# A change to a kernel

A Trainium2 kernel in Tile for eight cores. Each change is traced through the code before it is run; then its result is given, and at the end why.

## The inputs

From the reference program:

~~~python
kernel_name = 'mk_sandwich_d1_jaxref_r8_e8132b'
~~~

The reference program's inputs, by name, type and shape, before any split over the cores:

~~~text
L0_attn_hidden_states: bfloat16 [2, 512, 512]
L0_attn_in_proj_w: bfloat16 [18560, 512]
L0_attn_conv_w: bfloat16 [10240, 1, 4]
L0_attn_conv_b: bfloat16 [10240]
L0_attn_dt_bias: bfloat16 [128]
L0_attn_A_log: bfloat16 [128]
L0_attn_D: bfloat16 [128]
L0_attn_norm_w: bfloat16 [8192]
L0_attn_out_proj_w: bfloat16 [512, 8192]
L0_ffn_base_W: bfloat16 [512, 512]
L0_ffn_gate_W: bfloat16 [28, 512]
L0_ffn_lora_A: bfloat16 [28, 8, 512]
L0_ffn_lora_B: bfloat16 [28, 512, 8]
~~~

## The kernel

This version passes the check below.

~~~python
import concourse.bass as bass
import concourse.tile as tile
from concourse import mybir
ALL = ("core_a", "core_b", "hbm")
BF = mybir.dt.bfloat16
F32 = mybir.dt.float32
U32 = mybir.dt.uint32
AF = mybir.ActivationFunctionType
OP = mybir.AluOpType
GROUPS = [list(range(8))]
def input_shard_spec():
    return {
        "L0_attn_dt_bias": (ALL,),
        "L0_attn_A_log": (ALL,),
        "L0_attn_D": (ALL,),
        "L0_attn_norm_w": (ALL,),
        "L0_attn_out_proj_w": (None, ALL),
    }
def kernel(tc: tile.TileContext, ins: dict, outs: list) -> None:
    nc = tc.nc
    out = outs[0]
    x_in = ins["L0_attn_hidden_states"]
    W = ins["L0_attn_in_proj_w"]
    conv_w = ins["L0_attn_conv_w"]
    conv_b = ins["L0_attn_conv_b"]
    V, S, G, T, Y = nc.vector, nc.scalar, nc.gpsimd, nc.tensor, nc.sync
    EPS = 1e-5
    PE_CONV = {(0, 6), (0, 7), (0, 8), (0, 9), (1, 7), (1, 8), (1, 9)}
    ET = mybir.EngineType
    RS512 = 512.0 ** -0.5
    with (
        tc.sbuf_pool(name="const", bufs=1) as cp,
        tc.sbuf_pool(name="work", bufs=2) as wp,
        tc.sbuf_pool(name="w1", bufs=1) as w1,
        tc.sbuf_pool(name="w3", bufs=3) as w3,
        tc.sbuf_pool(name="w4", bufs=4) as w4,
        tc.psum_pool(name="psA", bufs=8) as psA,
        tc.manual_schedule(engines={ET.PE, ET.Activation, ET.DVE, ET.Pool}),
    ):
        pid = Y.partition_id()
        xt = [cp.tile([128, 4, 512], BF, name=f"xt{b}") for b in range(2)]
        def load_x(b, t0, n):
            S.dma_start(
                out=xt[b][:, t0 : t0 + n, :],
                in_=x_in[b, 128 * t0 : 128 * (t0 + n), :].rearrange("(t p) f -> p t f", p=128),
            )
        alog_bf = cp.tile([128, 16], BF, name="alog_bf")
        dtb_bf = cp.tile([128, 16], BF, name="dtb_bf")
        load_x(0, 0, 2)
        load_x(0, 2, 2)
        S.dma_start(out=alog_bf[:], in_=ins["L0_attn_A_log"][:].partition_broadcast(128))
        load_x(1, 0, 2)
        load_x(1, 2, 2)
        S.dma_start(out=dtb_bf[:], in_=ins["L0_attn_dt_bias"][:].partition_broadcast(128))
        WTdt = cp.tile([128, 4, 16], BF, name="WTdt")
        WTbc = cp.tile([128, 4, 256], BF, name="WTbc")
        WTx = cp.tile([128, 4, 1024], BF, name="WTx")
        WTg = cp.tile([128, 4, 1024], BF, name="WTg")
        def load_wg(q):
            Y.dma_start_transpose(
                out=WTg[:, :, 256 * q : 256 * q + 256],
                in_=W[bass.ds(pid * 1024 + 256 * q, 256), :],
            )
        load_wg(0)
        load_wg(1)
        load_wg(2)
        load_wg(3)
        Y.dma_start_transpose(out=WTbc[:, :, 0:128], in_=W[bass.ds(pid * 128 + 16384, 128), :])
        Y.dma_start_transpose(out=WTbc[:, :, 128:256], in_=W[bass.ds(pid * 128 + 17408, 128), :])
        Y.dma_start_transpose(out=WTdt[:], in_=W[bass.ds(pid * 16 + 18432, 16), :])
        cw_bf = cp.tile([128, 10, 4], BF, name="cw_bf")
        cb_bf = cp.tile([128, 10], BF, name="cb_bf")
        Y.dma_start(out=cw_bf[:, 8, :], in_=conv_w[bass.ds(pid * 128 + 8192, 128), 0, :])
        Y.dma_start(out=cw_bf[:, 9, :], in_=conv_w[bass.ds(pid * 128 + 9216, 128), 0, :])
        Y.dma_start(
            out=cw_bf[:, 0:8, :],
            in_=conv_w[bass.ds(pid * 1024, 1024), 0, :].rearrange("(c p) k -> p c k", p=128),
        )
        with nc.allow_non_contiguous_dma(reason="small per-channel vectors"):
            Y.dma_start(out=cb_bf[:, 8:9], in_=conv_b[bass.ds(pid * 128 + 8192, 128)].unsqueeze(1))
            Y.dma_start(out=cb_bf[:, 9:10], in_=conv_b[bass.ds(pid * 128 + 9216, 128)].unsqueeze(1))
            Y.dma_start(
                out=cb_bf[:, 0:8],
                in_=conv_b[bass.ds(pid * 1024, 1024)].rearrange("(c p) -> p c", p=128),
            )
        for q in range(4):
            Y.dma_start_transpose(
                out=WTx[:, :, 256 * q : 256 * q + 256],
                in_=W[bass.ds(pid * 1024 + (8192 + 256 * q), 256), :],
            )
        ones = cp.tile([128, 128], BF, name="ones")
        ident = cp.tile([128, 128], BF, name="ident")
        Um = cp.tile([128, 128], BF, name="Um")
        SL = cp.tile([128, 128], BF, name="SL")
        V.memset(ones[:], 1.0)
        mhalf = cp.tile([128, 4], F32, name="mhalf")
        V.memset(mhalf[:], -0.5)
        one_c = cp.tile([128, 1], F32, name="one_c")
        V.memset(one_c[:], 1.0)
        G.affine_select(out=ident[:], in_=ones[:], pattern=[[1, 128]], base=0, channel_multiplier=-1,
                        compare_op=OP.is_equal, fill=0.0)
        def rpow(dst, ms_ap, eps):
            p, n = dst.shape[0], dst.shape[1]
            tmp = wp.tile([128, 4], F32, name="rs_tmp", tag="rs_tmp")
            G.tensor_scalar(out=tmp[:p, 0:n], in0=ms_ap, scalar1=eps, scalar2=None, op0=OP.add)
            G.tensor_tensor(out=dst, in0=tmp[:p, 0:n], in1=mhalf[:p, 0:n], op=OP.pow)
        xT = [cp.tile([128, 4, 512], BF, name=f"xT{b}") for b in range(2)]
        ln_mv, ln_rs = {}, {}
        def ln_stats(b, ts):
            mv = cp.tile([128, len(ts), 2], F32, name=f"ln_mv{b}{ts[0]}")
            rs = cp.tile([128, len(ts)], F32, name=f"ln_rs{b}{ts[0]}")
            for u, t in enumerate(ts):
                st = wp.tile([128, 6], F32, name="ln_st", tag="ln_st")
                V.bn_stats(out=st[:], in_=xt[b][:, t, :])
                V.bn_aggr(out=mv[:, u, :], in_=st[:])
                ln_mv[b, t], ln_rs[b, t] = mv[:, u, :], rs[:, u : u + 1]
            rpow(rs[:], mv[:, :, 1], EPS)
        xh_t = {}
        def ln_norm(b, t):
            xh = wp.tile([128, 512], BF, name="xh", tag="xh")
            V.tensor_scalar(out=xh[:], in0=xt[b][:, t, :], scalar1=ln_mv[b, t][:, 0:1], scalar2=ln_rs[b, t],
                            op0=OP.subtract, op1=OP.mult)
            xh_t[b, t] = xh
        def ln_T(b, t, dve_evac=False):
            xh = xh_t[b, t]
            ps = psA.tile([128, 4, 128], BF, name="ps_xT", tag="A")
            for k in range(4):
                T.transpose(ps[:, k, :], xh[:, 128 * k : 128 * k + 128], ident[:])
            if dve_evac:
                V.tensor_copy(out=xT[b][:, :, 128 * t : 128 * t + 128], in_=ps[:])
            else:
                S.activation(xT[b][:, :, 128 * t : 128 * t + 128], ps[:], AF.Copy)
        cw = cp.tile([128, 10, 4], F32, name="cw")
        cb = cp.tile([128, 10], F32, name="cb")
        dtb = cp.tile([128, 16], F32, name="dtb")
        negA = cp.tile([128, 16], F32, name="negA")
        D_f = cp.tile([128, 8], F32, name="D_f")
        nw = cp.tile([128, 8], F32, name="nw")
        D_bf = cp.tile([128, 8], BF, name="D_bf")
        nw_bf = cp.tile([128, 8], BF, name="nw_bf")
        diag = {}
        for ct in range(6, 10):
            diag[ct] = cp.tile([128, 4, 128], BF, name=f"diag{ct}")
        def make_diag(ct):
            G.affine_select(out=diag[ct][:], in_=cw[:, ct, :].unsqueeze(2).to_broadcast([128, 4, 128]),
                            pattern=[[0, 4], [1, 128]], base=0, channel_multiplier=-1, compare_op=OP.is_equal, fill=0.0)
        z = w1.tile([128, 8, 16], F32, name="dt_z")
        nz = w1.tile([128, 8, 16], F32, name="dt_nz")
        dtl = w1.tile([128, 8, 16], F32, name="dt_l")
        dt = cp.tile([128, 8, 16], F32, name="dt")
        dtA = cp.tile([128, 8, 16], BF, name="dtA")
        ea = cp.tile([128, 3, 8, 16], F32, name="ea")
        wd = cp.tile([128, 8, 16], F32, name="wd")
        nUm = cp.tile([128, 128], BF, name="nUm")
        lsp = cp.tile([128, 2, 128], BF, name="lsp")
        sp = cp.tile([128, 3, 2, 128], BF, name="sp")
        rsd = w1.tile([128, 2, 128], F32, name="rsd")
        eaT = cp.tile([128, 128], BF, name="eaT")
        d_q = tc.dram_tile([16, 3, 8, 128], BF, name="d_q")
        d_c = tc.dram_tile([3, 128, 128], BF, name="d_c")
        d_e = tc.dram_tile([8, 2048], BF, name="d_e")
        FLOOR, BIG = -16.0, -29952.0
        dtAc = cp.tile([128, 128], BF, name="dtAc")
        Ll = cp.tile([128, 2, 8, 128], BF, name="Ll")
        Lr = cp.tile([128, 8, 4, 128], BF, name="Lr")
        hsel = cp.tile([128, 2], BF, name="hsel")
        rsel = cp.tile([128, 1], F32, name="rsel")
        def l_sel():
            idr = ident[:].rearrange("p (g r) -> p g r", r=32)
            with nc.allow_low_precision("sums of one 1 and zeros"):
                V.tensor_reduce(out=hsel[:], in_=idr[:, :, 4:10].rearrange("p g (c a) -> p c g a", c=2), op=OP.add,
                                axis=mybir.AxisListType.XY)
                V.tensor_reduce(out=rsel[:], in_=idr[:, :, 0:3], op=OP.add, axis=mybir.AxisListType.XY)
        def l_init():
            for g in range(4):
                r = slice(32 * g, 32 * g + 32)
                G.affine_select(out=Ll[r, 0, 0, :], in_=ones[r, :], pattern=[[1, 128]], base=54,
                                channel_multiplier=-6, compare_op=OP.is_ge, fill=0.0)
                G.affine_select(out=Ll[r, 0, 0, :], in_=Ll[r, 0, 0, :], pattern=[[-1, 128]], base=-49,
                                channel_multiplier=6, compare_op=OP.is_ge, fill=0.0)
                G.affine_select(out=Lr[r, 0, 0:2, :], in_=hsel[r, :].unsqueeze(2).to_broadcast([32, 2, 128]),
                                pattern=[[0, 2], [1, 128]], base=54, channel_multiplier=-6, compare_op=OP.is_ge,
                                fill=BIG)
        def l_rep1():
            V.tensor_scalar(out=Ll[:, 1, 0, :], in0=Ll[:, 0, 0, :], scalar1=rsel[:], scalar2=None, op0=OP.add)
            V.tensor_copy(out=Ll[:, 0, :, :], in_=Ll[:, 1, 0:1, :].to_broadcast([128, 8, 128]))
            V.tensor_copy(out=Ll[:, 1, 1:8, :], in_=Ll[:, 0, 1:8, :])
        def l_rep2():
            V.tensor_copy(out=Lr[:, 0, 2:4, :], in_=Lr[:, 0, 0:2, :])
            V.tensor_copy(out=Lr[:, 1:8, :, :], in_=Lr[:, 0:1, :, :].to_broadcast([128, 7, 4, 128]))
        def l_splits():
            V.tensor_copy(out=sp[:, 0, :, :], in_=psq_t[0][:, 0:2, :])
            V.tensor_tensor(out=rsd[:], in0=psq_t[0][:, 0:2, :], in1=sp[:, 0, :, :], op=OP.subtract)
            G.tensor_copy(out=sp[:, 1, :, :], in_=rsd[:])
            G.tensor_tensor(out=sp[:, 2, :, :], in0=rsd[:], in1=sp[:, 1, :, :], op=OP.subtract)
        def l_out():
            Y.dma_start(out=d_e.rearrange("t (h i) -> (t h) i", i=128), in_=eaT[:])
            Y.dma_start(out=d_c.rearrange("k p i -> p k i"), in_=sp[:, :, 0, :])
            for k in range(3):
                Y.dma_start(out=d_q[:, k, :, :].rearrange("h t j -> t h j"), in_=sp[:, k, 1, :])
        def l_in():
            for g in range(4):
                Y.dma_start(
                    out=Lr[32 * g : 32 * g + 3, 1:8, :, :].rearrange("k t h i -> k t (h i)"),
                    in_=d_c.rearrange("k (t g h) i -> g k t (h i)", g=4, h=4)[g, :, 1:8, :],
                )
                for u in range(2):
                    Y.dma_start(out=Ll[32 * g + 4 : 32 * g + 10, u, :, :].rearrange("r t j -> r (t j)"),
                                in_=d_q[4 * g + 2 * u : 4 * g + 2 * u + 2, :, :, :].rearrange("h k t j -> (h k) (t j)"))
        psq_t = {}
        def dt_mm():
            ps = psA.tile([128, 8, 16], F32, name="ps_dt", tag="A")
            for b in range(2):
                for t in range(4):
                    for k in range(4):
                        T.matmul(ps[:, 4 * b + t, :], lhsT=xT[b][:, k, 128 * t : 128 * t + 128], rhs=WTdt[:, k, :],
                                 start=(k == 0), stop=(k == 3))
            V.tensor_tensor(out=z[:], in0=ps[:], in1=dtb[:].unsqueeze(1).to_broadcast([128, 8, 16]), op=OP.add)
            V.scalar_tensor_tensor(out=nz[:], in0=z[:], scalar=-1.0, in1=z[:], op0=OP.mult, op1=OP.min)
        def dt_softplus():
            S.activation(nz[:], nz[:], AF.Exp)
            S.activation(dtl[:], nz[:], AF.Ln, bias=one_c[:])
        def dt_decay():
            V.scalar_tensor_tensor(out=dt[:], in0=z[:], scalar=0.0, in1=dtl[:], op0=OP.max, op1=OP.add)
            V.tensor_tensor(out=dtA[:], in0=dt[:], in1=negA[:].unsqueeze(1).to_broadcast([128, 8, 16]), op=OP.mult)
            V.tensor_scalar(out=nz[:], in0=dt[:], scalar1=1e-30, scalar2=None, op0=OP.max)
            S.activation(dtl[:], nz[:], AF.Ln)
            dl = dtl[:].rearrange("p a b -> p (a b)")
            G.tensor_copy(out=lsp[:, 0, :], in_=dl)
            G.tensor_tensor(out=lsp[:, 1, :], in0=dl, in1=lsp[:, 0, :], op=OP.subtract)
            V.tensor_scalar(out=dtAc[:], in0=dtA[:].rearrange("p a b -> p (a b)"), scalar1=FLOOR, scalar2=None,
                            op0=OP.max)
        def dt_cs():
            ps2 = psA.tile([128, 3, 128], F32, name="ps_cs", tag="A")
            for i, m in enumerate((Um, ones, SL)):
                T.matmul(ps2[:, i, :], lhsT=m[:], rhs=dtA[:].rearrange("p a b -> p (a b)"), start=True, stop=True)
            S.activation(ea[:].rearrange("p a b c -> p a (b c)"), ps2[:], AF.Exp)
            V.tensor_tensor(out=wd[:], in0=ea[:, 2, :, :], in1=dt[:], op=OP.mult)
            psq = psA.tile([128, 3, 128], F32, name="ps_q", tag="A")
            T.matmul(psq[:, 2, :], lhsT=dtA[:].rearrange("p a b -> p (a b)"), rhs=Um[:], start=True, stop=True)
            T.matmul(psq[:, 0, :], lhsT=dtAc[:], rhs=Um[:], start=True, stop=True)
            T.matmul(psq[:, 1, :], lhsT=dtAc[:], rhs=nUm[:], start=True, stop=False)
            T.matmul(psq[:, 1, :], lhsT=lsp[:, 0, :], rhs=ident[:], start=False, stop=False)
            T.matmul(psq[:, 1, :], lhsT=lsp[:, 1, :], rhs=ident[:], start=False, stop=True)
            S.activation(eaT[:], psq[:, 2, :], AF.Exp)
            psq_t[0] = psq
        xcm = [cp.tile([128, 10, 512], BF, name=f"xcm{b}") for b in range(2)]
        xtok = [cp.tile([128, 4, 1024], BF, name=f"xtok{b}") for b in range(2)]
        btok = [cp.tile([128, 4, 128], BF, name=f"btok{b}") for b in range(2)]
        NX = 4
        xraw = [cp.tile([128, 4 + 512], BF, name=f"xraw{i}") for i in range(NX)]
        for i in range(NX):
            V.memset(xraw[i][:, 0:4], 0.0)
        cnt = [0]
        pend = []
        def flush(n=0):
            while len(pend) > n:
                pend.pop(0)()
        def x_done(b, ct):
            if ct < 8:
                Y.dma_start_transpose(out=xtok[b][:, :, 128 * ct : 128 * ct + 128], in_=xcm[b][:, ct, :])
            elif ct == 8:
                Y.dma_start_transpose(out=btok[b][:], in_=xcm[b][:, 8, :])
        def proj_ct(b, ct, dve_first=False, dve_evac=False):
            ps = psA.tile([128, 512], F32, name="ps_x", tag="A")
            for k in range(4):
                w = WTx[:, k, 128 * ct : 128 * ct + 128] if ct < 8 else WTbc[:, k, 128 * (ct - 8) : 128 * (ct - 7)]
                T.matmul(ps[:], lhsT=w, rhs=xT[b][:, k, :], start=(k == 0), stop=(k == 3))
            if (b, ct) in PE_CONV:
                xr = xraw[cnt[0] % NX]
                cnt[0] += 1
                if dve_evac:
                    V.tensor_copy(out=xr[:, 4:], in_=ps[:])
                else:
                    S.activation(xr[:, 4:], ps[:], AF.Copy)
                def second():
                    ps2 = psA.tile([128, 512], F32, name="ps_c", tag="A")
                    for k in range(4):
                        T.matmul(ps2[:], lhsT=diag[ct][:, k, :], rhs=xr[:, 1 + k : 513 + k], start=(k == 0),
                                 stop=(k == 3))
                    S.activation(xcm[b][:, ct, :], ps2[:], AF.Silu, bias=cb[:, ct : ct + 1])
                    x_done(b, ct)
            else:
                acc = w4.tile([128, 512], F32, name="cacc", tag="cacc")
                if dve_first:
                    V.tensor_scalar(out=acc[:], in0=ps[:], scalar1=cw[:, ct, 3:4], scalar2=cb[:, ct : ct + 1],
                                    op0=OP.mult, op1=OP.add)
                else:
                    S.activation(acc[:], ps[:], AF.Identity, bias=cb[:, ct : ct + 1], scale=cw[:, ct, 3:4])
                for k in (2, 1, 0):
                    s = 3 - k
                    V.scalar_tensor_tensor(out=acc[:, s:], in0=ps[:, : 512 - s], scalar=cw[:, ct, k : k + 1],
                                           in1=acc[:, s:], op0=OP.mult, op1=OP.add)
                def second():
                    S.activation(xcm[b][:, ct, :], acc[:], AF.Silu)
                    x_done(b, ct)
            pend.append(second)
        gt = [cp.tile([128, 4, 1024], BF, name=f"gt{b}") for b in range(2)]
        def proj_gate(b, t, h):
            ps = psA.tile([128, 512], F32, name="ps_g", tag="A")
            for k in range(4):
                T.matmul(ps[:], lhsT=xT[b][:, k, 128 * t : 128 * t + 128], rhs=WTg[:, k, 512 * h : 512 * h + 512],
                         start=(k == 0), stop=(k == 3))
            S.activation(gt[b][:, t, 512 * h : 512 * h + 512], ps[:], AF.Silu)
        diagD = cp.tile([128, 8, 128], BF, name="diagD")
        WoT = cp.tile([128, 8, 512], BF, name="WoT")
        part = xT
        Rt, xdt, GTmt, Mt, yst, vt, vTt, rrt, zt, dect, state, Lt = ({} for _ in range(12))
        bt = lambda i: (i // 4, i % 4)
        def make_R(i):
            b, t = bt(i)
            Rt[i] = wp.tile([128, 16, 128], BF, name="R", tag="M")
            G.affine_select(out=Rt[i][:], in_=dtA[:, i, :].unsqueeze(2).to_broadcast([128, 16, 128]),
                            pattern=[[0, 16], [1, 128]], base=0, channel_multiplier=-1, compare_op=OP.is_ge, fill=0.0)
        def xv(i):
            b, t = bt(i)
            return xtok[b][:, t, :].rearrange("p (h d) -> p h d", d=64)
        def make_xd(i, eng):
            xdt[i] = w3.tile([128, 16, 64], BF, name="xd", tag="xd")
            eng.tensor_tensor(out=xdt[i][:], in0=xv(i), in1=wd[:, i, :].unsqueeze(2).to_broadcast([128, 16, 64]),
                              op=OP.mult)
        def make_xs(i, eng):
            eng.tensor_tensor(out=xv(i), in0=xv(i), in1=dt[:, i, :].unsqueeze(2).to_broadcast([128, 16, 64]),
                              op=OP.mult)
        def make_dec(i):
            b, t = bt(i)
            if t in (1, 2):
                dect[i] = w1.tile([128, 1024], BF, name="dec", tag="dec")
                for h in range(2):
                    hs = slice(512 * h, 512 * h + 512)
                    G.tensor_tensor(out=dect[i][:, hs].rearrange("p (h d) -> p h d", d=64),
                                    in0=state[i - 1][:, hs].rearrange("p (h d) -> p h d", d=64),
                                    in1=ea[:, 1, i, 8 * h : 8 * h + 8].unsqueeze(2).to_broadcast([128, 8, 64]),
                                    op=OP.mult)
        def do_GT(i):
            b, t = bt(i)
            tok = slice(128 * t, 128 * t + 128)
            ps = psA.tile([128, 128], F32, name="ps_G", tag="A")
            T.matmul(ps[:], lhsT=xcm[b][:, 8, tok], rhs=xcm[b][:, 9, tok], start=True, stop=True)
            GTmt[i] = wp.tile([128, 128], BF, name="GTm", tag="GTm")
            V.tensor_tensor(out=GTmt[i][:], in0=ps[:], in1=Um[:], op=OP.mult)
            Mt[i] = wp.tile([128, 16, 128], BF, name="M", tag="M")
        def do_L0(i, q):
            ps = psA.tile([128, 4, 128], F32, name="ps_L", tag="A")
            T.matmul(ps[:], lhsT=SL[:], rhs=Rt[i][:, 4 * q : 4 * q + 4, :], start=True, stop=True)
            Lt[i, q] = ps
        def do_L(i):
            for g in range(4):
                Lt[i, g] = psA.tile([128, 4, 128], F32, name="ps_L", tag="A")
            for u in range(2):
                for g in range(4):
                    r = slice(32 * g, 32 * g + 32)
                    T.matmul(Lt[i, g][:, 2 * u : 2 * u + 2, :], lhsT=Ll[r, u, i, :], rhs=Lr[r, i, 2 * u : 2 * u + 2, :],
                             start=True, stop=True, tile_position=(32 * g, 0))
        Ls = {}
        def do_E(i, q):
            if i < 2:
                if q == 0:
                    both = wp.tile([128, 16, 128], BF, name="L0", tag="CE")
                    Ls[i, 0], Ls[i, 1] = both[:, 0:8, :], both[:, 8:16, :]
            elif q % 2 == 0:
                Ls[i, q // 2] = wp.tile([128, 8, 128], BF, name="L", tag="L")[:]
            d = 4 * (q % 2)
            S.activation(Ls[i, q // 2][:, d : d + 4, :], Lt[i, q][:], AF.Exp)
        def do_M(i, j):
            src = Ls[i, j]
            V.tensor_tensor(out=Mt[i][:, 8 * j : 8 * j + 8, :], in0=src,
                            in1=GTmt[i][:].unsqueeze(1).to_broadcast([128, 8, 128]), op=OP.mult)
        eaB, CEt = {}, {}
        def load_eaB(i):
            k = len(eaB) % 2
            eaB[i] = WTg[:, :, 512 * k : 512 * k + 512]
            Y.dma_start(out=eaB[i], in_=d_e[i, :].rearrange("(q c) -> q c", q=4).partition_broadcast(128))
        def do_CE(i, lo, hi, eng):
            b, t = bt(i)
            if t == 0:
                return
            if i not in CEt:
                CEt[i] = wp.tile([128, 16, 128], BF, name="CE", tag="CE")
            tok = slice(128 * t, 128 * t + 128)
            eng.tensor_tensor(
                out=CEt[i][:, 4 * lo : 4 * hi, :].rearrange("p (q h) i -> p q h i", h=4),
                in0=eaB[i][:, lo:hi, :].rearrange("p q (h i) -> p q h i", h=4),
                in1=xcm[b][:, 9, tok].unsqueeze(1).unsqueeze(1).to_broadcast([128, hi - lo, 4, 128]), op=OP.mult)
        pss_t = {}
        def do_s(i, h):
            b, t = bt(i)
            if t == 3:
                return
            ps = psA.tile([128, 512], F32, name="ps_s", tag="A")
            T.matmul(ps[:], lhsT=btok[b][:, t, :], rhs=xdt[i][:, 8 * h : 8 * h + 8, :], start=True, stop=True)
            pss_t[i, h] = ps
        def do_Sn(i, h):
            b, t = bt(i)
            if t == 3:
                return
            if h == 0:
                state[i] = wp.tile([128, 1024], BF, name="Sn", tag="Sn")
            hs = slice(512 * h, 512 * h + 512)
            if t > 0:
                V.tensor_tensor(out=state[i][:, hs], in0=pss_t[i, h][:], in1=dect[i][:, hs], op=OP.add)
            else:
                V.tensor_copy(out=state[i][:, hs], in_=pss_t[i, h][:])
        psy_t = {}
        def do_y(i, h):
            b, t = bt(i)
            tok = slice(128 * t, 128 * t + 128)
            ps = psA.tile([128, 512], F32, name="ps_y", tag="A")
            for c in range(4):
                ct = 4 * h + c
                T.matmul(ps[:, 128 * c : 128 * c + 128], lhsT=xcm[b][:, ct, tok], rhs=diagD[:, ct, :],
                         start=(c == 0), stop=False, skip_group_check=True)
            for hh in range(8):
                hd = 8 * h + hh
                T.matmul(ps[:, 64 * hh : 64 * hh + 64], lhsT=Mt[i][:, hd, :], rhs=xv(i)[:, hd, :],
                         start=False, stop=(hh == 7 and t == 0), skip_group_check=True)
            for hh in range(8 if t else 0):
                hd = 8 * h + hh
                T.matmul(ps[:, 64 * hh : 64 * hh + 64], lhsT=CEt[i][:, hd, :],
                         rhs=state[i - 1][:, 64 * hd : 64 * hd + 64], start=False, stop=(hh == 7),
                         skip_group_check=True)
            psy_t[i, h] = ps
        def do_v(i, h):
            b, t = bt(i)
            if h == 0:
                vt[i] = wp.tile([128, 1024], BF, name="v", tag="v")
            V.tensor_tensor(out=vt[i][:, 512 * h : 512 * h + 512], in0=psy_t[i, h][:],
                            in1=gt[b][:, t, 512 * h : 512 * h + 512], op=OP.mult)
        pst_t = {}
        def do_T(i):
            if i < 4:
                vTt[i] = wp.tile([128, 8, 128], BF, name="vT", tag="vT")
                Y.dma_start_transpose(out=vTt[i][:], in_=vt[i][:])
                return
            ps = psA.tile([128, 8, 128], BF, name="ps_t", tag="A")
            for c in range(8):
                T.transpose(ps[:, c, :], vt[i][:, 128 * c : 128 * c + 128], ident[:])
            pst_t[i] = ps
            vTt[i] = wp.tile([128, 8, 128], BF, name="vT", tag="vT")
        def do_evac(i):
            if i < 4:
                return
            S.activation(vTt[i][:], pst_t[i][:], AF.Copy)
        def do_T_half(i, h):
            if h == 0:
                vTt[i] = wp.tile([128, 8, 128], BF, name="vT", tag="vT")
            ps = psA.tile([128, 4, 128], BF, name="ps_t", tag="A")
            for c in range(4):
                T.transpose(ps[:, c, :], vt[i][:, 512 * h + 128 * c : 512 * h + 128 * c + 128], ident[:])
            if h == 0:
                S.activation(vTt[i][:, 0:4, :], ps[:], AF.Copy)
            else:
                V.tensor_copy(out=vTt[i][:, 4:8, :], in_=ps[:])
        ss_t = {}
        def do_sq(i):
            ss_t[i] = wp.tile([128, 1], F32, name="ss", tag="ss")
            sq = w1.tile([128, 1024], BF, name="sq", tag="sq")
            S.activation(sq[:], vt[i][:], AF.Square, scale=1.0 / 32.0, accum_out=ss_t[i][:])
        def do_rr(i):
            rrt[i] = wp.tile([128, 1], F32, name="rr", tag="rr")
            rpow(rrt[i][:], ss_t[i][:], EPS)
        def do_out(i, half):
            if half == 0:
                zt[i] = psA.tile([128, 512], F32, name="ps_z", tag="A")
            for c in range(4 * half, 4 * half + 4):
                T.matmul(zt[i][:], lhsT=vTt[i][:, c, :], rhs=WoT[:, c, :], start=(c == 0), stop=(c == 7))
        def do_part(i):
            b, t = bt(i)
            S.activation(part[b][:, t, :], zt[i][:], AF.Copy, scale=rrt[i][:])
        baseT = cp.tile([128, 4, 512], BF, name="baseT")
        GAT = cp.tile([128, 4, 256], BF, name="GAT")
        gw = cp.tile([28, 512], BF, name="gw")
        lb = cp.tile([128, 4, 224], BF, name="lb")
        lbT = cp.tile([112, 2, 512], BF, name="lbT")
        GR = ((0, 0, 4), (1, 0, 4))
        xown = [cp.tile([16 * m, 512], BF, name=f"xown{g}") for g, (_, _, m) in enumerate(GR)]
        xoc = [cp.tile([16 * m, 512], BF, name=f"xoc{g}") for g, (_, _, m) in enumerate(GR)]
        iota_u = cp.tile([128, 28], mybir.dt.int32, name="iota_u")
        iota_f = cp.tile([128, 28], F32, name="iota_f")
        def ffn_loads():
            Y.dma_start_transpose(out=GAT[:, :, 0:224], in_=ins["L0_ffn_lora_A"][:, :, :].rearrange("e r d -> (e r) d"))
            Y.dma_start(out=gw[:], in_=ins["L0_ffn_gate_W"][:, :])
            lbv = ins["L0_ffn_lora_B"][:, :, :].rearrange("e (c p) r -> p c e r", p=128)
            for c in range(4):
                Y.dma_start(out=lb[:, c, :].rearrange("p (e r) -> p e r", r=8), in_=lbv[:, c, :, :])
            for g, (b, t0, m) in enumerate(GR):
                for u in range(m):
                    Y.dma_start(out=xown[g][16 * u : 16 * u + 16, :],
                                in_=x_in[b, bass.ds(pid * 16 + 128 * (t0 + u), 16), :])
        wsum = cp.tile([128, 16], F32, name="wsum")
        bsum = cp.tile([128, 4], F32, name="bsum")
        def scale_wo(ct):
            V.tensor_scalar(out=WoT[:, ct, :], in0=WoT[:, ct, :], scalar1=nw[:, ct : ct + 1], scalar2=None,
                            op0=OP.mult, op1=OP.add, accum_out=wsum[:, ct : ct + 1])
        def center_wo(cts):
            if 0 in cts:
                V.tensor_scalar(out=wsum[:, 8:16], in0=wsum[:, 0:8], scalar1=1.0 / 512.0, scalar2=None, op0=OP.mult)
            for ct in cts:
                V.tensor_scalar(out=WoT[:, ct, :], in0=WoT[:, ct, :], scalar1=wsum[:, 8 + ct : 9 + ct],
                                scalar2=None, op0=OP.subtract)
        lbs = {}
        def ffn_prep_g():
            ps = psA.tile([128, 4, 32], BF, name="ps_gw", tag="A")
            for k in range(4):
                T.transpose(ps[:, k, 0:28], gw[:, 128 * k : 128 * k + 128], ident[:28, :28])
            S.activation(GAT[:, :, 224:252], ps[:, :, 0:28], AF.Copy)
        def ffn_prep_t():
            for j in range(2):
                ps = psA.tile([128, 4, 128], BF, name="ps_lb", tag="A")
                for c in range(4):
                    T.transpose(ps[:112, c, :], lb[:, c, 112 * j : 112 * j + 112], ident[:])
                sm = wp.tile([112, 1], F32, name="lbs", tag="lbs")
                S.activation(lbT[:, j, :], ps[:112].rearrange("p c o -> p (c o)"), AF.Copy, accum_out=sm[:])
                lbs[j] = sm
        def ffn_prep_c():
            for j in range(2):
                sm = lbs[j]
                V.tensor_scalar(out=sm[:], in0=sm[:], scalar1=1.0 / 512.0, scalar2=None, op0=OP.mult)
                V.tensor_scalar(out=lbT[:, j, :], in0=lbT[:, j, :], scalar1=sm[:], scalar2=None, op0=OP.subtract)
        btree = {}
        def ffn_prep_b():
            n, src = 256, baseT
            tree = wp.tile([128, 4, 256], F32, name="tree", tag="M")
            while n >= 16:
                G.tensor_tensor(out=tree[:, :, 0:n], in0=src[:, :, 0:n], in1=src[:, :, n : 2 * n], op=OP.add)
                n, src = n // 2, tree
            btree[0] = tree
        def ffn_prep_b2():
            V.tensor_reduce(out=bsum[:], in_=btree[0][:, :, 0:16], op=OP.add, axis=mybir.AxisListType.X)
            V.tensor_scalar(out=bsum[:], in0=bsum[:], scalar1=1.0 / 512.0, scalar2=None, op0=OP.mult)
            G.tensor_tensor(out=baseT[:], in0=baseT[:], in1=bsum[:].unsqueeze(2).to_broadcast([128, 4, 512]),
                            op=OP.subtract)
        def xown_prep(g):
            n = 16 * GR[g][2]
            st = wp.tile([64, 6], F32, name="xo_st", tag="xo_st")
            mv = wp.tile([64, 2], F32, name="xo_mv", tag="xo_mv")
            V.bn_stats(out=st[:n], in_=xown[g][:])
            V.bn_aggr(out=mv[:n], in_=st[:n])
            V.tensor_scalar(out=xoc[g][:], in0=xown[g][:], scalar1=mv[:n, 0:1], scalar2=None, op0=OP.subtract)
        sel = cp.tile([128, 112], BF, name="sel")
        rx = [WTx[:, i // 2, 512 * (i % 2) : 512 * (i % 2) + 512] for i in range(8)]
        red = {}
        rx0 = WTx[:].rearrange("p k c -> p (k c)")[:, 0:2048].rearrange("p (t f) -> p t f", t=4)
        opened = {}
        def open_send0():
            S.activation(rx0[:, 0, 0:1], vTt[3][:, 0, 0:1], AF.Copy)
            cm = tc.collective(replica_groups=GROUPS, shared_outs=[rx0], sems=1)
            opened[0] = (cm, cm.__enter__())
        def send0():
            cm, cc = opened.pop(0)
            (recv,) = cc.sems
            inc = cc.remote_dma_broadcast_einops(rx0, part[0][:], remote_sem=recv,
                                                 rearrange="R (S q) t f -> S (R q) t f")
            cc.wait_inc(recv, inc, acquire=[rx0])
            cm.__exit__(None, None, None)
        def open_send(i):
            cm = tc.collective(replica_groups=GROUPS, shared_outs=[rx[i]], sems=1)
            opened[i] = (cm, cm.__enter__())
        def send(i):
            b, t = bt(i)
            cm, cc = opened.pop(i)
            (recv,) = cc.sems
            inc = cc.remote_dma_broadcast_einops(rx[i], part[b][:, t, :], remote_sem=recv,
                                                 rearrange="R (S q) f -> S (R q) f")
            cc.wait_inc(recv, inc, acquire=[rx[i]])
            cm.__exit__(None, None, None)
        def do_red(i):
            b, t = bt(i)
            g = b
            _, t0, m = GR[g]
            u = t - t0
            if u == 0:
                red[g] = psA.tile([16 * m, 512], F32, name="ps_red", tag="A")
            T.matmul(red[g][:], lhsT=sel[:, 48 - 16 * u : 48 - 16 * u + 16 * m], rhs=rx[i], start=(u == 0),
                     stop=(u == m - 1))
        fin = [cp.tile([16 * m, 512], BF, name=f"fin{g}") for g, (_, _, m) in enumerate(GR)]
        every = xt
        def gather(g):
            b, t0, m = GR[g]
            dst = every[b][:, t0 : t0 + m, :]
            with tc.collective(replica_groups=GROUPS, shared_outs=[dst], sems=1) as cc:
                (recv,) = cc.sems
                inc = cc.remote_dma_broadcast_einops(dst, fin[g][:], remote_sem=recv,
                                                     repeat="R (t q) f -> S (R q) t f", sizes={"q": 16})
                cc.wait_inc(recv, inc, acquire=[dst])
            Y.dma_start(out=out[b, 128 * t0 : 128 * (t0 + m), :].rearrange("(t p) f -> p t f", p=128), in_=dst)
        class Tail:
            def __init__(self, g):
                self.g, self.n = g, 16 * GR[g][2]
                self.w = {k: cp.tile([self.n, 1], F32, name=f"{k}_{g}") for k in
                          ("ms1", "rs1", "ms2", "rs2", "e3", "ms3", "s3", "df", "ex", "p0")}
            def tl(self, name, shape, dt):
                return cp.tile(shape, dt, name=f"{name}_{self.g}")
            def sqacc(self, src, dst):
                j = w1.tile([128, 1024], BF, name="sq", tag="sq")
                S.activation(j[: self.n, 0:512], src, AF.Square, scale=RS512, accum_out=dst)
            def s1(self):
                w = self.w
                self.sqacc(red[self.g][:], w["ms1"][:])
                rpow(w["rs1"][:], w["ms1"][:], EPS)
            def s2a(self):
                w, n = self.w, self.n
                self.x1c = w1.tile([64, 512], BF, name="x1c", tag="x1c")
                V.scalar_tensor_tensor(out=self.x1c[:n], in0=red[self.g][:], scalar=w["rs1"][:], in1=xoc[self.g][:],
                                       op0=OP.mult, op1=OP.add)
                self.sqacc(self.x1c[:n], w["ms2"][:])
            def s2(self):
                w, n = self.w, self.n
                ps = psA.tile([128, 4, n], BF, name="ps_x2", tag="A")
                for k in range(4):
                    T.transpose(ps[:, k, :], self.x1c[:n, 128 * k : 128 * k + 128], ident[:n, :n])
                self.x2T = self.tl("x2T", [128, 4, n], BF)
                V.tensor_copy(out=self.x2T[:], in_=ps[:])
                rpow(w["rs2"][:], w["ms2"][:], EPS)
                G.tensor_scalar(out=w["e3"][:], in0=w["ms2"][:], scalar1=EPS, scalar2=EPS, op0=OP.add, op1=OP.mult)
            def s3(self):
                n = self.n
                self.psg = psA.tile([n, 32], F32, name="ps_lg", tag="A")
                self.psr = psA.tile([n, 256], F32, name="ps_r", tag="A")
                for ps, lo, hi in ((self.psg, 224, 252), (self.psr, 0, 224)):
                    for k in range(4):
                        T.matmul(ps[:, 0 : hi - lo], lhsT=self.x2T[:, k, :], rhs=GAT[:, k, lo:hi], start=(k == 0),
                                 stop=(k == 3))
            def s3b(self):
                self.psb = psA.tile([self.n, 512], F32, name="ps_b", tag="A")
                for k in range(4):
                    T.matmul(self.psb[:], lhsT=self.x2T[:, k, :], rhs=baseT[:, k, :], start=(k == 0), stop=False)
            def s4a(self):
                w, n = self.w, self.n
                self.m8, self.i8 = self.tl("m8", [n, 8], F32), self.tl("i8", [n, 8], U32)
                self.if8, self.q0, self.q1 = (self.tl("if8", [n, 8], F32), self.tl("q0", [n, 28], F32),
                                              self.tl("q1", [n, 28], F32))
                lg = self.psg[:, 0:28]
                V.max(out=self.m8[:], in_=lg)
                V.tensor_tensor(out=w["df"][:], in0=self.m8[:, 1:2], in1=self.m8[:, 0:1], op=OP.subtract)
                S.activation(w["ex"][:], w["df"][:], AF.Exp, scale=w["rs2"][:])
                V.max_index(out=self.i8[:], in_max=self.m8[:], in_values=lg)
                V.tensor_copy(out=self.if8[:], in_=self.i8[:])
                for q, j in ((self.q0, 0), (self.q1, 1)):
                    V.tensor_scalar(out=q[:], in0=iota_f[:n], scalar1=self.if8[:, j : j + 1], scalar2=None,
                                    op0=OP.is_equal)
            def s4b(self):
                w, n = self.w, self.n
                V.tensor_scalar(out=w["p0"][:], in0=w["ex"][:], scalar1=0.5, scalar2=0.5, op0=OP.mult, op1=OP.add)
                V.scalar_tensor_tensor(out=self.q0[:], in0=self.q1[:], scalar=w["ex"][:], in1=self.q0[:],
                                       op0=OP.mult, op1=OP.add)
                V.reciprocal(out=w["p0"][:], in_=w["p0"][:])
                self.hg = self.tl("hg", [n, 224], BF)
                V.scalar_tensor_tensor(out=self.hg[:].rearrange("p (e r) -> p e r", r=8),
                                       in0=self.psr[:, 0:224].rearrange("p (e r) -> p e r", r=8), scalar=w["p0"][:],
                                       in1=self.q0[:].unsqueeze(2).to_broadcast([n, 28, 8]), op0=OP.mult, op1=OP.mult)
            def s5(self):
                n = self.n
                psh = psA.tile([112, 2, n], BF, name="ps_h", tag="A")
                for j in range(2):
                    T.transpose(psh[:, j, :], self.hg[:, 112 * j : 112 * j + 112], ident[:n, :n])
                self.hT = self.tl("hT", [112, 2, n], BF)
                V.tensor_copy(out=self.hT[:], in_=psh[:])
            def s6(self):
                for j in range(2):
                    T.matmul(self.psb[:], lhsT=self.hT[:, j, :], rhs=lbT[:, j, :], start=False, stop=(j == 1))
                self.x1f = w1.tile([64, 512], F32, name="x1f", tag="x1f")
                V.scalar_tensor_tensor(out=self.x1f[: self.n], in0=red[self.g][:], scalar=self.w["rs1"][:],
                                       in1=xown[self.g][:], op0=OP.mult, op1=OP.add)
                self.sqacc(self.psb[:], self.w["ms3"][:])
                rpow(self.w["s3"][:], self.w["ms3"][:], self.w["e3"][:])
            def s7(self):
                V.scalar_tensor_tensor(out=fin[self.g][:], in0=self.psb[:], scalar=self.w["s3"][:],
                                       in1=self.x1f[: self.n], op0=OP.mult, op1=OP.add)
        eA = cp.tile([128, 16], F32, name="eA")
        warm = cp.tile([128, 512], BF, name="warm")
        V.memset(warm[:], 0.0)
        def keep_warm(n):
            ps = psA.tile([128, 512], F32, name="ps_w", tag="A")
            for _ in range(n):
                T.matmul(ps[:], lhsT=warm[:, 0:128], rhs=warm[:], start=True, stop=True)
        keep_warm(11)
        S.activation(eA[:], alog_bf[:], AF.Exp)
        ln_stats(0, (0,))
        ln_stats(0, (1,))
        ln_norm(0, 0)
        ln_T(0, 0)
        ln_stats(0, (2, 3))
        ln_norm(0, 1)
        ln_T(0, 1)
        proj_gate(0, 0, 0)
        ln_norm(0, 2)
        ln_norm(0, 3)
        ln_T(0, 2)
        ln_T(0, 3)
        G.affine_select(out=Um[:], in_=ones[:], pattern=[[1, 128]], base=0, channel_multiplier=-1,
                        compare_op=OP.is_ge, fill=0.0)
        G.affine_select(out=SL[:], in_=ones[:], pattern=[[-1, 128]], base=0, channel_multiplier=1,
                        compare_op=OP.is_gt, fill=0.0)
        V.tensor_scalar(out=nUm[:], in0=Um[:], scalar1=-1.0, scalar2=None, op0=OP.mult)
        G.iota(iota_u[:], pattern=[[1, 28]], base=0, channel_multiplier=0)
        proj_gate(0, 0, 1)
        ln_stats(1, (0, 1))
        ln_stats(1, (2, 3))
        l_sel()
        l_init()
        proj_gate(0, 1, 0)
        ln_norm(1, 0)
        ln_norm(1, 1)
        ln_T(1, 0)
        ln_T(1, 1)
        proj_gate(0, 1, 1)
        for t in (2, 3):
            ln_norm(1, t)
            ln_T(1, t)
        V.tensor_copy(out=iota_f[:], in_=iota_u[:])
        V.memset(sel[:], 0.0)
        with nc.allow_low_precision("sums of one 1 and seven 0"):
            V.tensor_reduce(out=sel[:, 48:64], in_=ident[:].rearrange("p (r q) -> p q r", q=16), op=OP.add,
                            axis=mybir.AxisListType.X)
        V.tensor_copy(out=dtb[:], in_=dtb_bf[:])
        V.tensor_scalar(out=negA[:], in0=eA[:], scalar1=-1.0, scalar2=None, op0=OP.mult)
        V.tensor_copy(out=cw[:], in_=cw_bf[:])
        V.tensor_copy(out=cb[:], in_=cb_bf[:])
        make_diag(8)
        make_diag(9)
        with nc.allow_non_contiguous_dma(reason="small per-channel vectors"):
            dv = ins["L0_attn_D"][:].rearrange("(c two) -> two c", two=2)
            G.dma_start(out=D_bf[0:64, :], in_=dv[0, :].partition_broadcast(64))
            G.dma_start(out=D_bf[64:128, :], in_=dv[1, :].partition_broadcast(64))
            G.dma_start(out=nw_bf[:], in_=ins["L0_attn_norm_w"][:].rearrange("(c p) -> p c", p=128))
        dt_mm()
        dt_softplus()
        proj_ct(0, 8, dve_evac=True)
        proj_ct(0, 9, dve_evac=True)
        dt_decay()
        make_R(0)
        make_R(1)
        proj_ct(0, 0, dve_first=True)
        dt_cs()
        l_rep1()
        l_rep2()
        l_splits()
        l_out()
        l_in()
        proj_ct(0, 1, dve_first=True)
        proj_ct(0, 2, dve_first=True)
        for q in range(4):
            do_L0(0, q)
            do_E(0, q)
        for q in range(4):
            do_L0(1, q)
            do_E(1, q)
        flush(2)
        G.tensor_copy(out=nw[:], in_=nw_bf[:])
        G.tensor_copy(out=D_f[:], in_=D_bf[:])
        make_diag(7)
        make_diag(6)
        gates = [(b, t, h) for h in range(2) for b in range(2) for t in range(4) if b or t > 1]
        seq = ("g X03 P07 X04 g P06 X05 g P18 X10 P19 X11 g P17 X12 g X13 X14 g X15 g X16 g g g g g").split()
        nwo = [0]
        for item in seq:
            if item == "g":
                proj_gate(*gates.pop(0))
                if len(gates) == 5:
                    load_eaB(1)
                continue
            b, ct = int(item[1]), int(item[2])
            proj_ct(b, ct, dve_evac=False)
            flush(3)
            if item == "X03":
                Y.dma_start_transpose(out=baseT[:], in_=ins["L0_ffn_base_W"][:, :])
                Y.dma_start_transpose(out=WoT[:], in_=ins["L0_attn_out_proj_w"][:, :])
            if item in ("X13", "X14", "X15", "X16"):
                scale_wo(nwo[0])
                scale_wo(nwo[0] + 1)
                nwo[0] += 2
            if item == "X03":
                for c in range(8):
                    G.affine_select(out=diagD[:, c, :], in_=D_f[:, c : c + 1].to_broadcast([128, 128]),
                                    pattern=[[1, 128]], base=0, channel_multiplier=-1, compare_op=OP.is_equal,
                                    fill=0.0)
            if item == "X05":
                ffn_loads()
            if item == "X10":
                ffn_prep_b()
            if item == "X11":
                ffn_prep_b2()
            if item == "P17":
                for i in range(3):
                    make_xd(i, G)
                make_xs(0, G)
                make_xs(1, G)
            if item == "X16":
                for i in range(2):
                    do_GT(i)
                    do_M(i, 0)
                    do_M(i, 1)
        flush(0)
        load_eaB(2)
        P0, P1 = Tail(0), Tail(1)
        POOL = {2: [4], 3: [5, 6]}
        NEXT = {1: 3, 2: 5, 3: 6, 5: 7}
        for i in range(7):
            n = i + 1
            if i == 1:
                ffn_prep_g()
            if i > 0:
                do_evac(i - 1)
            if n < 7:
                do_CE(n, 2, 4, G)
            if i == 5:
                send0()
            if i == 6:
                send(4)
            if i > 4:
                open_send(i - 1)
            if i > 0:
                do_GT(n)
                do_L(n)
            if i == 0:
                center_wo(range(8))
            do_s(i, 0)
            do_s(i, 1)
            do_Sn(i, 0)
            do_Sn(i, 1)
            if i == 6:
                for j in range(4):
                    do_red(j)
                P0.s1()
                do_CE(7, 0, 4, V)
                P0.s2a()
            if i > 0:
                for q in range(4):
                    do_E(n, q)
                do_M(n, 0)
                do_sq(i - 1)
                do_rr(i - 1)
            make_dec(n)
            do_y(i, 0)
            do_v(i, 0)
            if i > 0:
                do_M(n, 1)
            do_y(i, 1)
            do_v(i, 1)
            if i < 4:
                do_T(i)
            if n < 7:
                do_CE(n, 0, 2, V)
            if n in NEXT:
                load_eaB(NEXT[n])
            if i == 6:
                P0.s2()
            if i == 3:
                ffn_prep_t()
            if i > 0:
                do_out(i - 1, 0)
                do_out(i - 1, 1)
                do_part(i - 1)
            if i == 6:
                P0.s3()
                P0.s4a()
            if i == 4:
                open_send0()
            for k in POOL.get(i, []):
                make_xd(k, G)
            if i >= 4:
                do_T(i)
            if i in (1, 2):
                xown_prep(i - 1)
            if i == 4:
                ffn_prep_c()
        send(5)
        open_send(6)
        do_evac(6)
        do_sq(6)
        do_rr(6)
        P0.s4b()
        do_y(7, 0)
        do_v(7, 0)
        P0.s5()
        P0.s3b()
        P0.s6()
        do_out(6, 0)
        do_y(7, 1)
        do_v(7, 1)
        do_T_half(7, 0)
        do_out(6, 1)
        P0.s7()
        do_sq(7)
        do_part(6)
        do_T_half(7, 1)
        send(6)
        open_send(7)
        do_out(7, 0)
        do_out(7, 1)
        do_rr(7)
        do_part(7)
        send(7)
        gather(0)
        for j in range(4, 7):
            do_red(j)
        keep_warm(6)
        do_red(7)
        P1.s1()
        keep_warm(9)
        P1.s2a()
        P1.s2()
        keep_warm(2)
        P1.s3()
        P1.s4a()
        P1.s3b()
        P1.s4b()
        keep_warm(2)
        P1.s5()
        P1.s6()
        P1.s7()
        gather(1)
~~~

## The check

Each version is built for the chip and then run in the instruction-level simulator with its race detector on. The run must end, and the outputs must be finite and agree with the reference within bounds. A version can fail by a data race, a semaphore race, a deadlock, NaN or inf, wrong values, a read of memory that it has not written, or a refusal by the build. The simulator fills memory that was never written with NaN and refuses most reads of bytes that still belong to an earlier tile. Tile gives a tile its slot at its first write; tiles of one tag take their slots in the order in which the code first writes them, while other ready work may be reordered; a deadlock over slots is found when the kernel is built. The race detector takes semaphore waits and drains, with what follows from them, as order. Queue order serves between TensorE's matmuls and transposes, except in the row-tile case below; on another engine it does not order a compute instruction's write after an earlier compute instruction's read, whatever the distance. It also counts as data races, when nothing orders them, two engines on one PSUM bank and 32-partition quadrant, reads included; two matmuls from different row tiles of one tiling mode into one bank and quadrant; and two Pool instructions in which different Q7 cores both read or both write the same 16 partitions, the cores being counted from each operand's start partition. A wait on an engine's compute instruction covers its earlier compute instructions. Most reads of SBUF or PSUM bytes last written under another tensor's name are refused, padding included.

## Change 1, to the kernel above

~~~diff
--- before.py
+++ after.py
@@ -736,8 +736,6 @@
         l_rep1()
         l_rep2()
         l_splits()
-        l_out()
-        l_in()
         proj_ct(0, 1, dve_first=True)
         proj_ct(0, 2, dve_first=True)
         for q in range(4):
@@ -753,7 +751,6 @@
         make_diag(6)
         gates = [(b, t, h) for h in range(2) for b in range(2) for t in range(4) if b or t > 1]
         seq = ("g X03 P07 X04 g P06 X05 g P18 X10 P19 X11 g P17 X12 g X13 X14 g X15 g X16 g g g g g").split()
-        nwo = [0]
         for item in seq:
             if item == "g":
                 proj_gate(*gates.pop(0))
@@ -766,31 +763,34 @@
             if item == "X03":
                 Y.dma_start_transpose(out=baseT[:], in_=ins["L0_ffn_base_W"][:, :])
                 Y.dma_start_transpose(out=WoT[:], in_=ins["L0_attn_out_proj_w"][:, :])
-            if item in ("X13", "X14", "X15", "X16"):
-                scale_wo(nwo[0])
-                scale_wo(nwo[0] + 1)
-                nwo[0] += 2
+            if item == "X11":
+                ffn_prep_b2()
+            if item in ("X10", "X11"):
+                i = int(item[2])
+                do_GT(i)
+                do_M(i, 0)
+                do_M(i, 1)
+            if item in ("P17", "X12"):
+                for ct in range(4):
+                    scale_wo(ct + 4 * (item == "X12"))
+            if item == "X13":
+                center_wo(range(8))
             if item == "X03":
                 for c in range(8):
                     G.affine_select(out=diagD[:, c, :], in_=D_f[:, c : c + 1].to_broadcast([128, 128]),
                                     pattern=[[1, 128]], base=0, channel_multiplier=-1, compare_op=OP.is_equal,
                                     fill=0.0)
-            if item == "X05":
+            if item == "X11":
+                l_out()
+                l_in()
                 ffn_loads()
             if item == "X10":
                 ffn_prep_b()
-            if item == "X11":
-                ffn_prep_b2()
             if item == "P17":
                 for i in range(3):
                     make_xd(i, G)
                 make_xs(0, G)
                 make_xs(1, G)
-            if item == "X16":
-                for i in range(2):
-                    do_GT(i)
-                    do_M(i, 0)
-                    do_M(i, 1)
         flush(0)
         load_eaB(2)
         P0, P1 = Tail(0), Tail(1)
@@ -813,8 +813,6 @@
             if i > 0:
                 do_GT(n)
                 do_L(n)
-            if i == 0:
-                center_wo(range(8))
             do_s(i, 0)
             do_s(i, 1)
             do_Sn(i, 0)
~~~

### Trace

1. Hunks in order.
 - Hunk 1: `l_out()` and `l_in()` leave their place after `l_splits()`. They touch `sp`, `eaT`, `d_e`, `d_c`, `d_q`, `Lr` and `Ll`.
 - Hunk 2: `nwo = [0]` is dropped.
 - Hunk 3: in the item loop, `scale_wo` moves from X13..X16 to P17 (ct 0..3) and X12 (ct 4..7). `center_wo(range(8))` moves to X13. `do_GT`/`do_M` of 0 and 1 move from X16 to X10 and X11. `ffn_prep_b2` stays at X11 but goes ahead of `do_GT(1)`. `ffn_loads` moves from X05 to X11, behind `l_out` and `l_in`. Among the tags and buffers touched: M, GTm, A; `WoT`, `wsum`, `bsum`, `baseT`.
 - Hunk 4: `center_wo` leaves trip i == 0 of the main loop.

2. Does `load_eaB(1)` read `d_e` before `l_out` writes it? `gates` holds 6 entries per h, 12 in all. It runs when `len(gates) == 5`, so after the seventh g. Counting in `seq`: g1 first, g2 after X04, g3 after X05, g4 after X11, g5 after X12, g6 after X14, g7 after X15. X11 comes ahead of g7, so the `d_e` write is traced first and the read gets a dependency on it. The destination is `WTg[:, :, 0:512]` (k = 0). The h = 0 gates that read it are the two batch-0 tokens 0 and 1 done early and the first six of the list, all before g7. It closes at `if len(gates) == 5:`.

3. Do `sp` and `eaT` survive until X11? Both are `cp` tiles with names of their own, written only by `l_splits` and by `S.activation(eaT[:], ...)`. Nothing later writes them, so the stores at X11 carry the same bytes.

4. Does anything read `Lr` or `Ll` before the late `l_in`? The first reader is `do_L(n)` under `if i > 0`, so n = 2 at i = 1, after the whole item loop. Chunks 0 and 1 use `do_L0`, which reads `SL` and `Rt`. The base patterns come from `l_rep1` and `l_rep2`, still ahead of `l_in`, so the DMA rows land on top as before. The chain `l_out` to `l_in` passes through DRAM tiles. The Trainium skill says a DMA reading what another wrote needs its completion semaphore; the dependency on `d_c` and `d_q` supplies that wait, because each store is still traced before its load.

5. Inputs of `do_GT(0)` at X10 and `do_GT(1)` at X11. Both have b = 0 and read `xcm[0][:, 8, tok]` and `xcm[0][:, 9, tok]`. The pending list before the loop is (0,8), (0,9), (0,0), (0,1), (0,2). `flush(2)` pops the first three, so both rows are written well before X10. `Um` is written at the start. `Ls[0, j]` and `Ls[1, j]` come from `do_E` before that flush. `int(item[2])` gives 0 for X10 and 1 for X11. Every operand has a writer.

6. Slots of tag M (wp, bufs=2), the place most changed. The old first-write order was R0, R1, tree, M0, M1, M2. Now, at item X10, `do_GT(0)`/`do_M(0, ...)` stand above `if item == "X10": ffn_prep_b()`, so the order is R0, R1, M0, tree, M1, M2.
 - M0 takes one of the R slots, since `do_L0(0, q)` and `do_L0(1, q)` are finished readers in code order.
 - The tree takes the other R slot.
 - M1 needs a third occupancy. M0 lives until `do_y(0, 1)` in the main loop, so M1 must get the tree's slot.
 - At X11 `ffn_prep_b2()` stands above `do_GT(i)`. Its `V.tensor_reduce(out=bsum[:], in_=btree[0]...)` is the tree's last read, ahead of `do_M(1, 0)`.

7. Would a strict rotation give M1 the slot of M0 and deadlock? That would need slots handed out by index instead of by freedom. The code can be tested on it. In tag A with 8 slots, `red[0]` is first written at i = 6 and last read in `P0.s6()`. After it come ps_y(6,0), ps_y(6,1), ps_x2, ps_z, ps_lg, ps_r, ps_t and ps_y(7,0). The eighth of these would fall on the slot of `red[0]` before its release under rotation, and this version builds. So slots come from those that are free, and M1 takes the tree's. M2 at i = 1 follows `do_y(0, 1)` of i = 0 and gets M0's slot.

8. Can the cross-engine waits around that slot form a cycle? M1 on DVE waits for the tree's release, which waits for the reduce earlier on DVE. The reduce waits for the Pool additions of `ffn_prep_b`, which wait for `baseT` (DMA issued at X03) and for an R slot released by PE. Pool's preceding work is `make_diag(7)`, `make_diag(6)` and `diagD`, which need `cw`, `D_f` and nothing later. Every edge goes back in code order, so no cycle exists. The tree is [128, 4, 256] F32, 4096 bytes per partition, equal to 16*128*2 for M, so the tag's size is unchanged.

9. Other tags. GTm has two slots for GTm0 and GTm1; GTm2 at i = 1 follows `do_M(0, 1)`. Tag CE holds the two L0 tiles; `CEt[1]` at i = 0 is written after `do_M(0, 1)` has read the first. In tag A, the ps_G tiles are read at once by the `GTmt` multiply, and the ps_x tiles are read by their convolution or evacuation inside `proj_ct`, so no set of eight is held.

10. `scale_wo`. P17 stands before X12 in `seq`. P17 gives `4 * False` = 0, ct 0..3; X12 gives ct 4..7. Each column of `wsum[:, 0:8]` is written exactly once, and `center_wo` at X13 reads all eight into columns 8..15 and then subtracts. `nw` is copied before the loop and `WoT` is loaded at X03. No reader of `WoT` precedes `do_out(0, 0)` at i = 1. Centering happens once, since the i == 0 call is gone. `nwo` has no use left.

11. `ffn_prep_b2` writes `bsum` and then subtracts on `baseT` by Pool. Its tree was completed at X10, one item of the X kind earlier. The Pool order is still tree, subtraction, then `make_xd` at P17, so no new Pool neighbours arise. `baseT` is next read in `s3b`.

12. `ffn_loads` at X11. `gw` is read at i = 1 (`ffn_prep_g`), `xown[0]` at i = 1, `lb` at i = 3, and `GAT[:, :, 0:224]` in the tails. The ACT write to `GAT` covers columns 224..251, disjoint from the DMA. All loads precede their readers.

13. Crossbar traffic. The transposing DMAs still issue only from SP, and the first `send0()` comes at i = 5, after the `vT` transposes of i < 4. The skill's warning about transposes beside remote writes meets no new overlap.

14. Weighing. The riskiest new access is the first write of M1 in a two-slot tag where M0 is already live. It closes on `ffn_prep_b2()` standing before `do_GT(i)` at X11, with free-slot allocation shown by the life of `red[0]`. The second is `load_eaB(1)`, closed by g7 lying after X11. No operand, shape or arithmetic changes, so the forecast is a pass.

Verdict before the run: it passes the check (chance of passing: 90 in 100).

### Result

The version passed the check.

## Why change 1 passed

A near version deadlocked:

~~~text
concourse.bass_interp.DeadlockException: Deadlock detected!
Tile M_727 (needed by I-728, InstTensorTensor from kernel.py::367) is waiting for a slot of tag 'M' (without tag= or offset=, a tile's tag is its name) of pool 'work' (bufs=2); all of that tag's slots are held by M_689, tree_692.
Tile ps_g_903 (needed by I-904, InstMatmult from kernel.py::302) is waiting for a slot of tag 'A' of pool 'psA' (bufs=8); all of that tag's slots are held by ps_g_872, ps_g_891, ps_g_897, ps_x_790, ps_x_816, ps_x_837, ps_x_860, ps_x_879.
If the tiles on a line above must be live at the same time, raise bufs= for their tag or give some of them another tag.
[cut]
~~~

From that version to this one:

~~~diff
--- before.py
+++ after.py
@@ -764,4 +764,6 @@
                 Y.dma_start_transpose(out=baseT[:], in_=ins["L0_ffn_base_W"][:, :])
                 Y.dma_start_transpose(out=WoT[:], in_=ins["L0_attn_out_proj_w"][:, :])
+            if item == "X11":
+                ffn_prep_b2()
             if item in ("X10", "X11"):
                 i = int(item[2])
@@ -785,6 +787,4 @@
             if item == "X10":
                 ffn_prep_b()
-            if item == "X11":
-                ffn_prep_b2()
             if item == "P17":
                 for i in range(3):
~~~

The tightest place is tag `M` of pool `work`, with bufs=2. At item X10 `do_M(0, ...)` and then `ffn_prep_b()` make the first writes of M0 and `tree`, taking the two slots that `do_L0` freed from R0 and R1. M0 stays live until `do_y(0, 1)` in the main loop, so at X11 M1 can only take the tree's slot. The tree's last reader is the `V.tensor_reduce(out=bsum[:], in_=btree[0][:, :, 0:16], ...)` in `ffn_prep_b2()`. This version calls it above `do_GT(i)` and `do_M(1, 0)`, so the release comes first on DVE, which `manual_schedule` lists.

The near version called `ffn_prep_b2()` after them. Its message says that M_727, needed by I-728 (an InstTensorTensor; with M_689 as M0, M1's first multiply in `do_M`), waits while M_689 and tree_692 hold both slots. The reduce that would free the tree stood behind I-728, and `do_y(0, 1)` lay later still. The `ps_g_903` line is likely a consequence: stalled DVE work leaves five `ps_x` tiles not fully read, and three `ps_g` tiles wait behind ACT work that needs DVE's results.

The deciding rule comes from the checker's terms and the message: a tile takes its slot at its first write, and a slot must be free by then. In the original kernel both M tiles came at X16, long after the reduce at X11.

On a chip. No chip run of this version is shown, and a pass in the simulator leaves that open.

The trace in hindsight. The forecast was right. Step 6 decided it: it put M0, the tree and M1 in order and found the reduce ahead of `do_M(1, 0)`; step 8 closed the cycle question. The near run's holders, M_689 and tree_692, confirm its slot account.

Step 4 is false in "The first reader is `do_L(n)`": `l_rep1` already reads `Ll[:, 0, 0, :]` and `l_rep2` reads `Lr[:, 0, 0:2, :]` before `l_in`. What first occurs in `do_L` is a read of the loaded rows, so its conclusion stands.

Step 10's "No reader of `WoT` precedes `do_out(0, 0)`" is also too wide: `scale_wo` and `center_wo` read it in place before that. No matmul does, so its conclusion stands.

Step 7's "this version builds" can rest only on the printed kernel, which passes the check; the change leaves its `red[0]` lines as they are, so the count of eight holds.

To carry over. When a tile's first write is moved earlier within a shared two-slot tag, list the tag's first writes in order and check that the last read freeing the needed slot is issued before the new first write, above all when both sit on one manually scheduled engine.
